# A change to a kernel

A Trainium2 kernel in raw Bass. Each change is traced through the code before it is run; then its result is given, and at the end why.

## The inputs

From the reference program:

~~~python
kernel_name = 'mk_adaln_ffn_d1_seqx_r4_66b874'
~~~

The reference program's inputs, by name, type and shape:

~~~text
x: float32 [4, 512, 512]
cond_2048: float32 [4, 512]
L0_cond_W_emb: float32 [512, 1024]
L0_cond_b_emb: float32 [1024]
L0_cond_g_norm: float32 [512]
L0_cond_W_qkv: float32 [512, 1536]
L0_cond_g_q: float32 [32]
L0_cond_g_k: float32 [32]
L0_cond_W_out: float32 [512, 512]
L0_ffn_ln1_w: float32 [512]
L0_ffn_ln2_w: float32 [512]
L0_ffn_kv_d_w: float32 [512, 128]
L0_ffn_q_d_w: float32 [512, 128]
L0_ffn_k_u_w: float32 [128, 256]
L0_ffn_v_u_w: float32 [128, 512]
L0_ffn_q_u_w: float32 [128, 256]
L0_ffn_rope_k_w: float32 [512, 256]
L0_ffn_rope_q_w: float32 [128, 256]
L0_ffn_o_w: float32 [512, 512]
L0_ffn_sh_gate: float32 [512, 256]
L0_ffn_sh_up: float32 [512, 256]
L0_ffn_sh_down: float32 [256, 512]
L0_ffn_r_gate: float32 [7, 512, 256]
L0_ffn_r_up: float32 [7, 512, 256]
L0_ffn_r_down: float32 [7, 256, 512]
L0_ffn_router_w: float32 [512, 7]
L0_ffn_router_b: float32 [7]
~~~

## The kernel

This version passes the check below. Parts that the changes do not touch are left out, as marked.

~~~python
from contextlib import ExitStack
import math
import numpy as np
import concourse.bass as bass
from concourse import mybir
F32 = mybir.dt.float32
F32R = mybir.dt.float32r
I32 = mybir.dt.int32
ALU = mybir.AluOpType
ACT = mybir.ActivationFunctionType
AX = mybir.AxisListType
P = 128
B, S, D = 4, 512, 512
NT, NC = S // P, D // P
H, DH = 16, 32
RD = DH // 2
# ... lines 17 to 20 left out
HPG, NG = P // DH, H * DH // P
SCALE = float(DH) ** -0.5
# ... lines 23 to 26 left out
XSTACK = 3 * DH
NSTK = 8
VW = DH + 1
NPR = H // 2
HALF = P // 2
OW = HALF + VW
# ... lines 33 to 57 left out
def by_turns(k, p):
    return k == NB - 1 and p >= NPR - 2
def beside_heads(k):
    i, j, after, at = k - 1, k + 1, k + 2, {}
    def put(steps, keys):
        for m, key in zip(steps, keys):
# ... lines 64 to 67 left out
    for b in (i, k):
        past = STEPS_H * (k - b)
        for p in range(NPR if b >= 0 else 0):
            if not by_turns(b, p):
                keys = [(11, ("sums", b, p))]
                if p % 2:
# ... lines 74 to 76 left out
                    keys += [(14, ("inverse", b, c)), (17, ("inverse_out", b, c)), (19, ("inverse_in", b, c)),
# ... lines 78 to 121 left out
    if k == NB - 1:
        put((63,), [("back", k, NPR - 2)])
# ... lines 124 to 141 left out
    return key[0] in ("x", "turn") and key[1] < B and key[-1] != "k"
# ... lines 143 to 149 left out
    return LAG_LO if is_plain(key) or key[0] in ("x", "turn", "kv_d", "q_d", "x2") and not is_value(key) else 0
# ... lines 151 to 160 left out
AFTER = [("back", LAST, NPR - 1), ("turn_o", LAST, NC - 1)] + [("out", LAST, t) for t in range(NT)]
# ... lines 162 to 166 left out
def head_of(p, side):
    return p // 2 * HPG + p % 2 + 2 * side
def slot_of(p, side):
    return p % 4 * 2 + side
def max_turn(M):
    p, m = divmod(M + TURN_AHEAD, STEPS_P)
    return p if m == 0 and 0 < p < NB * NPR else None
def loads_at(m):
# ... lines 175 to 177 left out
    return (q // NPR, q % NPR),
# ... lines 179 to 198 left out
LATE = range(ROUTED.stop, NTILES)
# ... lines 200 to 228 left out
    def wait_read(self, eng, m):
        m = self.item(m)
        eng.wait_ge(self.free[m % self.n], m // self.n + 1)
# ... lines 232 to 235 left out
def build(nc, x_d, cond_d, wemb_d, bemb_d, gnorm_d, wqkv_d, gq_d, gk_d, wout_d, ln1_d, ln2_d, kvd_d,
# ... lines 237 to 246 left out
    with ExitStack() as ctx:
        sem = lambda name: ctx.enter_context(nc.semaphore(name))
        psum = ctx.enter_context(nc.psum_tensor("psum", [P, 8, 512], F32))
# ... lines 250 to 269 left out
        nmax, rden = small("nmax", [P, 2, 2 * NT]), small("prob_sums", [P, HPG * NT])
# ... lines 271 to 316 left out
        raw, inv = rest("o_chunk", [P, 2, S]), rest("inverse_sums", [P, S])
        oc = at("o_by_tokens", rest.where - 4 * S, [P, NT, P])
        ev = rest("o_pair", [P, S])
# ... lines 320 to 384 left out
        sums_ld, heads_mv = [sem(f"prob_sums_loaded{i}") for i in range(2)], sem("odd_pair_moved")
        inv_ok, inv_st, inv_ld = sem("sums_inverted"), sem("inverse_sums_stored"), sem("inverse_sums_loaded")
# ... lines 387 to 390 left out
        ring = Ring("ring", sem, (0, 1), RING_NO)
# ... lines 392 to 404 left out
        routed, out_st = sem("slots_ready"), sem("output_stored")
        experts_known = sem("expert_of_tile_ready")
        sum2_ld, sum_ld = sem("second_sums_loaded"), [sem(f"sums_loaded{b}") for b in range(B)]
        late_ok, summed = sem("late_tiles_added"), sem("sums_added")
        XB, GB, HB, YB = (4, 5), (2, 3), 6, 7
        X2_SLOT, ROUTER_SLOT, CHOOSE_SLOT, COUNT_SLOT, READ_SLOT = 1, 2, 3, 5, 10
        STEP_CONST, STEP_FIRST, STEP_COUNTED, STEP_PLACED, STEP_SLOTS, STEP_CHUNK = 11, 20, 30, 42, 48, 3
        HI_EARLY = {0: ((1, 0), (1, 1)), 1: ((3, 0),), 2: ((3, 1),), 3: ((3, 2),), 4: ((2, 0),), 5: ((2, 2),), 6: ((4, 1),),
                    7: ((5, 0),), 8: ((5, 2),), 9: ((6, 1),), 11: ((0, 1),)}
        HI_LATE = {0: ((1, 2),), 4: ((2, 1),), 5: ((4, 0),), 6: ((4, 2),), 7: ((5, 1),), 8: ((6, 0),), 9: ((6, 2),),
                   10: ((0, 0),), 11: ((0, 2),)}
        TABLE_MID, TABLE_LATE = {7: (0,), 8: (2,), 9: (4,), 10: (6, 7)}, {7: (1,), 8: (3,), 9: (5,)}
        CHUNKS = 2 * B
        side = psum[:, 0, :]
        hit = side[:, 0:NT * NROUTED].rearrange("p (j n) -> p j n", n=NROUTED)
        upto_p = side[:, 160:160 + P]
        prob = side[:, 288:288 + B * NT * NE].rearrange("p (j e) -> p j e", e=NE)
        slot_e = side[:, 288:288 + B * NT * NE].rearrange("p (j e) -> p j e", e=NE)
        def step_chunk(n):
            return STEP_SLOTS + (n + 1) * STEP_CHUNK
        CONSTANTS, MEMORY = 9, 4
        def before(key, kind):
            return sum(x[0] == kind for x in IN_ORDER[:IN_ORDER.index(key)])
        W2_D, W2_KU, W2_Q, W2_VU = 0, 2048, 2304, 2816
        W2_LOADS = {41: (0, 1), 44: (2,), 49: (3, 4), 52: (5, 6)}
        W2_CUT = [(n * 512, 512) for n in range(6)] + [(3072, 256)]
        def wait_stack(eng, p):
            eng.wait_ge(stack_ld[p % 4], 96 * (p // 4 + (1 if p % 4 else 2)))
        FIRST_PARTS, FIRST_SIDE = {"k": {0: 2, 1: 2, 2: 3}, "q": {0: 0, 1: 1, 2: 0}}, {"k": 1, "q": 0}
        block = ctx.enter_context(nc.Block())
        @block.sync
        def _(sp):
            def split_no(j, g):
                return NG * j + g + 1
            def store_k(j, g):
                ring.wait_read(sp, ("turn", j, g, "k"))
                if j >= 2:
                    for a in range(2):
                        wait_stack(sp, NPR * (j - 2) + 2 * g + a)
                sp.dma_start(split_s[j % 2, g][:, 2:4], split[:, 2:4, :].bitcast(F32)).then_inc(k_st, 16)
            def store_q(j, g):
                sp.wait_ge(v_lo, VALUE_NO["turn", j, g, "q"] + 1)
                sp.dma_start(split_s[j % 2, g][:, 0:2], split[:, 0:2, :].bitcast(F32)).then_inc(q_st, 16)
            def store_part(j, n):
                c, a = PARTS[n]
                if n == 0:
                    for p in range(NPR):
                        wait_stack(sp, NPR * (j - 2) + p)
                if a < 2:
                    ring.wait_read(sp, ("part", j, n))
                else:
                    sp.wait_ge(rot_lo, 4 * (j - B) + rotary_no(c, a - 2) + 1)
                heads, rows = ((slice(8 * a, 8 * a + 8), slice(0, RD)) if a < 2 else
                               (slice(0, H), slice(RD + RD // 2 * (a - 2), RD + RD // 2 * (a - 1))))
                to = split_s[j % 2].rearrange("g (h p) c t -> (g h) p c t", p=DH)
                role = 2 * "qk".index(c)
                sp.dma_start(to[heads, rows, role:role + 2, :],
                             (split[:, 2 * a:2 * a + 2, :] if a < 2 else rotated[rotary_no(c, a - 2)][:, :, :]).bitcast(F32))\
                    .then_inc(part_st[a] if a < 2 else rot_st, 16)
            def load_pair(k, q):
                p = NPR * k + q
                if p >= 4:
                    sk.wait_full(sp, STEPS_P * (p - 4) + STEPS_P - 1)
                src = split_s[k % 2, q // 2].rearrange("(h p) c t -> p c h t", p=DH)
                heads, at_ = slice(q % 2, HPG, 2), p % 4 * 2
                for n, (stored, parts) in enumerate(((k_st, (2, 2, 3)), (q_st, (0, 1, 0)))):
                    if k < B:
                        sp.wait_ge(stored, 16 * split_no(k, q // 2))
                    else:
                        sp.wait_ge(part_st[n], 16 * 2 * (k - B + 1))
                        sp.wait_ge(rot_st, 16 * 4 * (k - B + 1))
                    for role, c in enumerate(parts):
                        sp.dma_start(stack[DH * role:DH * role + DH, 1 - n, at_:at_ + 2, :].bitcast(F32),
                                     src[:, c, heads, :]).then_inc(stack_ld[p % 4], 16)
            def place_first(c):
                for role in FIRST_PARTS[c]:
                    sp.dma_start(stack[DH * role:DH * role + DH, FIRST_SIDE[c], 0, :].bitcast(F32),
                                 split[0:DH, FIRST_PARTS[c][role], :].bitcast(F32)).then_inc(stack_ld[0], 16)
            def place_rows(p):
                ring.wait_read(sp, ("max", p))
# ... lines 485 to 504 stand in the diff
            def load_inverse(k, c):
                sp.wait_ge(inv_st, 16 * (NC * k + c + 1))
                if NC * k + c:
                    sp.wait_ge(o_div, NC * k + c)
                sp.dma_start(inv[:, :], inv_s.unsqueeze(1).broadcast_to([HPG, DH, S])).then_inc(inv_ld, 16)
            def load_x(j):
                if j:
                    ring.wait_full(sp, ("x", j - 1, NC - 1))
                if j < B:
                    src = x_d[j].rearrange("(t p) n -> p t n", p=P)
                else:
                    src = x1_s[j - B]
                    sp.wait_ge(y1_st, 16 * (j - B + 1))
                sp.dma_start(xt[:, :, :], src).then_inc(x_ld, 16)
            def store_x1(i):
                for t in (NT - 2, NT - 1):
                    ring.wait_read(sp, ("out", i, t))
                sp.dma_start(x1_s[i], yt[:, :, :]).then_inc(y1_st, 16)
            def load_x1(i):
                if i > B:
                    ring.wait_full(sp, ("x2", i - 1, NC - 1))
                    sp.wait_ge(x2_st, 16 * (i - B))
                else:
                    ring.wait_full(sp, ("out", B - 1, NT - 1))
                    sp.wait_ge(y1_st, 16 * B)
                sp.dma_start(res[:, :, :], x1_s[i - B]).then_inc(x1_ld, 16)
            def load_y(i):
                if i > B:
                    sp.wait_ge(acc_st, 16 * (i - B))
                else:
                    sp.wait_ge(y1_st, 16 * B)
                sp.dma_start(yt[:, :, :], x_d[i - B].rearrange("(t p) n -> p t n", p=P)).then_inc(r_ld, 16)
            def load_rows(i):
                if i >= 2:
                    sp.wait_ge(t_mm, i - 1)
                sp.dma_start(xg[:, i % 2, :], x2_s[rows_at(i):rows_at(i) + P, :]).then_inc(xg_ld[i % 2], 16)
            def store_acc(i):
                sp.wait_ge(acc_ok, NT * (i - B + 1))
                sp.dma_start(by_batch(acc_s)[i - B], yt[:, :, :]).then_inc(acc_st, 16)
            def store_x2(i):
                sp.wait_ge(h_n, NT * (i - B + 1))
                sp.dma_start(by_batch(x2_s)[i - B], res[:, :, :]).then_inc(x2_st, 16)
            sp.dma_start(vrow[0:16, :], cond_d.rearrange("b (c p) -> (b c) p", p=P)).then_inc(v_ld, 16)
            for row, rows, src in ((16, 8, bemb_d), (24, 4, gnorm_d), (28, 4, ln1_d)):
                sp.dma_start(vrow[row:row + rows, :], src.rearrange("(c p) -> c p", p=P)).then_inc(v_ld, 16)
            for row, src in ((32, gq_d), (33, gk_d)):
                sp.dma_start(vrow[row:row + 1, :].rearrange("a (h d) -> a h d", d=DH),
                             src.rearrange("(a d) -> a d", a=1).unsqueeze(1).broadcast_to([1, HPG, DH])).then_inc(v_ld, 16)
            load_x(0)
            for n in range(2):
                sp.dma_start(wemb[:, 2 * n:2 * n + 2, :],
                             wemb_d.rearrange("(k p) n -> p k n", p=P)[:, 2 * n:2 * n + 2]).then_inc(wemb_ld, 16)
            for c in range(NC):
                sp.dma_start(w1_raw[:, c, :], wqkv_d[c * P:(c + 1) * P, :]).then_inc(w1_ld[c // 2], 16)
            sp.dma_start(rwt[:, :, 0:NR], rw_d.rearrange("(c p) e -> p c e", p=P)).then_inc(v2_ld, 16)
            sp.dma_start(rb[:, 0:NR], rb_d.rearrange("(a e) -> a e", a=1).broadcast_to([P, NR])).then_inc(v2_ld, 16)
            sp.dma_start(o1_raw[:, :, :], wout_d.rearrange("(c p) n -> p c n", p=P)).then_inc(o1_ld, 16)
            sp.wait_ge(c_ok, CONSTANTS)
            for t_ in (acc_s, acc2_s, x2_s):
                sp.dma_start(t_[B * S:, :], oh[:, 0, :].bitcast(F32)).then_inc(spare_set, 16)
            for i in LATE:
                sp.dma_start(acc2_s[rows_at(i):rows_at(i) + P, :], oh[:, 0, :].bitcast(F32)).then_inc(spare_set, 16)
            load_x(1)
            store_k(0, 0)
            place_first("k")
            store_q(0, 0)
            place_first("q")
            load_pair(0, 1)
            store_k(0, 1)
            store_q(0, 1)
            for q in (2, 3):
                load_pair(0, q)
            w2_parts = [(0, 128, kvd_d), (128, 128, qd_d), (256, 256, rk_d), (W2_KU, 256, ku_d), (W2_Q, 256, qu_d),
                        (W2_Q + 256, 256, rq_d), (W2_VU, 512, vu_d)]
            for k in range(NB):
                i, j = k - 1, k + 1
                for m in range(STEPS_H):
# ... lines 582 to 590 stand in the diff
                    for key in BESIDE[k].get(m - 2, ()):
                        if key[0] == "turn":
                            {"k": store_k, "q": store_q}[key[3]](*key[1:3])
                        if is_plain(key):
                            store_part(*key[1:])
                    for key in BESIDE[k].get(m - 2, ()):
                        if key[0] == "rot_lo":
                            for n, part in enumerate(PARTS):
                                if part[0] == key[2] and part[1] >= 2:
                                    store_part(key[1], n)
                    if k == B - 1 and m == 2:
                        ring.wait_full(sp, ("turn", B - 1, NG - 1, "q"))
                        for n, src in enumerate((cos_d, sin_d)):
                            sp.dma_start(rope[:, n, :], src).then_inc(rope_ld, 16)
                    for next_, q in loads_at(m):
                        if k + next_ < NB and (k or m):
                            load_pair(k + next_, q)
                    if i >= B and m == 20:
                        load_y(i)
                    if B <= k < LAST and m == 61:
                        load_x1(k)
                    if m == (22 if k == 0 else 6) and k + 2 < NB:
                        load_x(k + 2)
                    if i >= 0 and phase(i) == 1 and m == (38 if k == B - 2 else 46):
                        store_x1(i)
                    if i >= 0 and phase(i) == 2 and m == 46:
                        store_acc(i)
                    if i >= 0 and phase(i) == 2 and m == 54:
                        store_x2(i)
                    if k == B - 2 and m in W2_LOADS:
                        if m == min(W2_LOADS):
                            ring.wait_full(sp, ("v", B - 1, NT - 1))
                        for n in W2_LOADS[m]:
                            to, width, src = w2_parts[n]
                            if to < W2_KU:
                                out = w2_raw[:, 0:W2_KU].rearrange("p (c n) -> p c n", c=NC)[:, :, to:to + width]
                                sp.dma_start(out, src.rearrange("(c p) n -> p c n", p=P)).then_inc(w2_ld, 16)
                            else:
                                sp.dma_start(w2_raw[:, to:to + width], src).then_inc(w2_ld, 16)
                    if k == B and m == 54:
                        ring.wait_full(sp, ("out", B - 1, NT - 1))
                        sp.dma_start(o2_raw[:, :, :], ow_d.rearrange("(c p) n -> p c n", p=P)).then_inc(o2_ld, 16)
                        sp.dma_start(ln2row[:, :], ln2_d.rearrange("(a n) -> a n", a=1).broadcast_to([P, D])).then_inc(o2_ld, 16)
                    if k == LAST and m == 44:
                        sp.wait_ge(x2_st, 16 * (B - 2))
                        for tile in range(2):
                            load_rows(tile)
                    if k == NB - 1 and m == 38:
                        ring.wait_full(sp, ("v", LAST, NT - 1))
                        for to, src in ((0, gate_d), (INNER, up_d)):
                            sp.dma_start(es_raw[:, 0:NC, to:to + INNER],
                                         src[0].rearrange("(c p) i -> p c i", p=P)).then_inc(es_ld, 16)
                        sp.dma_start(es_raw[:, NC:, :], down_d[0].rearrange("(c p) i -> p c i", p=P)).then_inc(es_ld, 16)
            load_y(LAST)
            load_x1(LAST)
            def store(i):
                sp.wait_ge(y_out, i + 1)
                sp.dma_start(acc2_s[i * P:(i + 1) * P, :], yb[:, i % 2, :]).then_inc(y_st[i % 2], 16)
            def load_expert(e):
                for at_, src in ((0, gate_d), (INNER, up_d)):
                    sp.dma_start(ew_raw[e][:, 0:NC, at_:at_ + INNER],
                                 src[1 + e].rearrange("(c p) i -> p c i", p=P)).then_inc(er_ld[e], 16)
                sp.dma_start(ew_raw[e][:, NC:, :], down_d[1 + e].rearrange("(c p) i -> p c i", p=P)).then_inc(er_ld[e], 16)
            sk.wait_full(sp, NSTEPS - 1)
            sp.wait_ge(x2_st, 16 * (B - 1))
            for i in range(2, 4):
                load_rows(i)
            load_expert(1)
            ring.wait_full(sp, ("out", LAST, NT - 1))
            load_expert(3)
            store_acc(LAST)
            store_x2(LAST)
            for s in range(NSHARED):
                if s + 4 < NSHARED:
                    if s + 4 == 3 * NT:
                        sp.wait_ge(x2_st, 16 * B)
                    load_rows(s + 4)
                store(s)
                if s == 0:
                    load_expert(2)
# ... lines 671 to 696 left out
        def _(pe):
# ... lines 698 to 706 left out
            def turn(key, src):
                ring.wait_free(pe, key)
                for t in range(NT):
                    last = nc.tensor.transpose(psum[:, ring.bank(key), t * P:(t + 1) * P], src(t), ident[:, :])
# ... lines 711 to 734 left out
            def beside(key):
# ... lines 736 to 776 left out
                elif kind == "back":
                    p, = at_
                    o.wait_read(pe, NPR * j + p)
                    ring.wait_free(pe, key)
                    for t in range(NT):
                        last = nc.tensor.transpose(psum[:, ring.bank(key), t * P:t * P + OW],
                                                   (ev if p % 2 else raw[:, p // 2 % 2, :])[0:OW, t * P:(t + 1) * P],
# ... lines 784 to 828 left out
            def scores(M):
                k, q, side, t = head_step(M)
# ... lines 831 to 834 left out
                st = stack[0:XSTACK, :, slot_of(q, side)]
# ... lines 836 to 843 left out
            def scores_t(M):
                k, q, side, t = head_step(M)
# ... lines 846 to 852 left out
                st = stack[0:XSTACK + 1, :, slot_of(q, side)]
# ... lines 854 to 858 left out
            def pv(M):
                k, q, side, t = head_step(M)
                p, at_ = M // STEPS_P, side * HALF
# ... lines 862 to 868 left out
                nc.tensor.matmul(psum[at_:at_ + VW, o.bank(p), lo:S], vals[k % 2][:, t, head_of(q, side), :], probs[:, M % NX, lo:S],
# ... lines 870 to 957 left out
            def down(i):
# ... lines 959 to 962 left out
                else:
                    o.wait_read(pe, NB * NPR - 1)
# ... lines 965 to 986 left out
            beside(("back", LAST, NPR - 1))
# ... lines 988 to 1018 left out
        def _(act):
            def copy(out, src):
                return nc.scalar.activation(out, src, ACT.Copy)
# ... lines 1022 to 1030 left out
            def beside(key):
# ... lines 1032 to 1083 left out
                elif kind == "v":
# ... lines 1085 to 1087 left out
                    ring.cleared(copy(vals[j % 2][:, t, :, 0:DH], bank_of(key).rearrange("p (h d) -> p h d", d=DH)), key)
# ... lines 1089 to 1098 left out
                elif kind == "o_split":
# ... lines 1100 to 1105 left out
                    copy(oh[:, c, :], raw[:, c % 2, :]).then_inc(o_hi, 1)
# ... lines 1107 to 1109 left out
            def place_first(c):
                for role in FIRST_PARTS[c]:
                    act.dma_start(stack[DH * role:DH * role + DH, FIRST_SIDE[c], 1, :].bitcast(F32),
                                  split[2 * DH:3 * DH, FIRST_PARTS[c][role], :].bitcast(F32)).then_inc(stack_ld[0], 16)
            def max_rows(p):
                key = ("max", p)
                ring.cleared(copy(mrow[DH * (p % 2):DH * (p % 2) + 2 * NT, :], bank_of(key)[0:2 * NT, 0:P]), key)
            def pair_out(p):
                act.wait_ge(pv_mm, STEPS_P * (p + 1))
                if p % 2:
                    act.wait_ge(sums_ld[1], 32 * (p // 2))
                    act.wait_ge(heads_mv, 32 * (p // 2))
                    to = ev
                else:
                    if p >= 4:
                        act.wait_ge(o_lo, p // 2 - 1)
                    to = raw[:, p // 2 % 2, :]
                o.cleared(copy(to[0:OW, :], psum[0:OW, o.bank(p), :]), p)
# ... lines 1128 to 1181 left out
                    if key[0] in ("wo1", "w2", "wo2", "ws"):
                        weights(key)
                    else:
                        beside(key)
            pair_out(NB * NPR - 1)
            def split_expert(e, c):
                if c == 0:
                    act.wait_ge(er_ld[e], 48)
                    if e == 0:
                        act.wait_ge(experts_known, 1)
                    if e == 2:
                        act.wait_ge(x2_st, 16 * B)
                nc.scalar.activation(erh[:, e, 2 * c:2 * c + 2, :], ew_raw[e][:, 2 * c:2 * c + 2, :],
                                     ACT.Copy).then_inc(er_hi, 1)
            def hi_of_x(i):
                act.wait_ge(t_mm, i + 1)
                if i >= 2:
                    act.wait_ge(g_mm, i - 1)
                nc.scalar.activation(xth[:, i % 2].rearrange("p c t -> p (c t)"), psum[:, XB[i % 2], :],
                                     ACT.Copy).then_inc(x_hi, 1)
            def silu(i):
                act.wait_ge(g_mm, i + 1)
                if i >= 2:
                    act.wait_ge(h_v, i - 1)
                nc.scalar.activation(sg[:, i % 2, :], psum[:, GB[i % 2], 0:INNER], ACT.Silu).then_inc(g_silu, 1)
            def hi_of_h(i):
                act.wait_ge(h_mm, i + 1)
                if i >= 2:
                    act.wait_ge(y_mm, i - 1)
                q = i % 2
                nc.scalar.activation(hth[:, q].rearrange("p n t -> p (n t)"), psum[:, HB, q * INNER:(q + 1) * INNER],
                                     ACT.Copy).then_inc(h_hi, 1)
            def shared_out(i):
                q = i % 2
                act.wait_ge(y_mm, i + 1)
                if 2 <= i < NSHARED:
                    act.wait_ge(y_st[q], 16 * (i // 2))
                to = late_y[:, LATE.index(i), :] if i in LATE else yb[:, q, :]
                nc.scalar.activation(to, psum[:, YB, :], ACT.Copy, scale=1.0 / SCALING).then_inc(y_out, 1)
            hi_of_x(0)
            hi_of_x(1)
            beside(("turn_o", LAST, NC - 1))
            silu(0)
            for t in range(NT):
                beside(("square2", LAST, t))
            for s in range(NTILES):
                hi_of_h(s)
                if s + 2 < NTILES:
                    hi_of_x(s + 2)
                if s == X2_SLOT:
                    beside(("x2", LAST, 0))
                    beside(("x2", LAST, 1))
                if s + 1 < NTILES:
                    silu(s + 1)
                if s == X2_SLOT:
                    beside(("x2", LAST, 2))
                    beside(("x2", LAST, 3))
                for e, c in HI_EARLY.get(s, ()):
                    split_expert(e, c)
                if s not in ROUTED:
                    shared_out(s)
                if s == CHOOSE_SLOT - 1:
                    act.wait_ge(lg_ok, B)
                    nc.scalar.activation(tied[:, :, :], logits[:, :, :], ACT.Exp, scale=-1.0).then_inc(g_exp, 1)
                for e, c in HI_LATE.get(s, ()):
                    split_expert(e, c)
        @block.gpsimd
        def _(pool):
            nc.gpsimd.memset(ident[:, :], 0.0).then_inc(c_ok, 1)
            nc.gpsimd.memset(vs[:, :, 0:P], 0.0).then_inc(c_ok, 1)
            nc.gpsimd.memset(causal[:, :], 0.0).then_inc(c_ok, 1)
            nc.gpsimd.memset(below[:, :], 1.0).then_inc(c_ok, 1)
            pool.wait_ge(c_ok, 4)
            nc.gpsimd.affine_select(out=ident[:, :], in_=ident[:, :], compare_op=ALU.not_equal, fill=1.0, base=0,
                                    pattern=[[-1, P]], channel_multiplier=1).then_inc(c_ok, 1)
            nc.gpsimd.affine_select(out=vs[:, 0, 0:P], in_=vs[:, 0, 0:P], compare_op=ALU.is_ge, fill=NEG, base=0,
                                    pattern=[[1, P]], channel_multiplier=-1).then_inc(c_ok, 1)
            nc.gpsimd.affine_select(out=causal[:, S - P:], in_=causal[:, S - P:], compare_op=ALU.is_ge, fill=NEG, base=0,
                                    pattern=[[-1, P]], channel_multiplier=1).then_inc(c_ok, 1)
            nc.gpsimd.affine_select(out=below[:, :], in_=below[:, :], compare_op=ALU.is_ge, fill=0.0, base=-1,
# ... lines 1262 to 1267 stand in the diff
                nc.gpsimd.tensor_tensor(out, vs[:, n % 2, :], hi.bitcast(F32), ALU.subtract).then_inc(v_lo, 1)
            def beside(key):
                kind, j, *at_ = key
                if kind == "x" and j < B:
                    c, = at_
                    lo_of_value(key, xh[:, c, :], xl[:, c, :])
                elif kind == "turn" and j < B and at_[1] == "q":
                    lo_of_value(key, split[:, 0, :], split[:, 1, :])
                elif kind == "qk" and j < B:
                    n, = at_
                    t, c = divmod(n, 2)
                    ring.wait_read(pool, key)
                    n += 2 * NT * j
                    if n >= 2:
                        pool.wait_ge(hsum, n - 1)
                    if at_[0] == 0:
# ... lines 1284 to 1289 stand in the diff
                    nc.gpsimd.tensor_tensor(ol[:, c, :], raw[:, c % 2, :], oh[:, c, :].bitcast(F32),
                                            ALU.subtract).then_inc(o_lo, 1)
                elif kind == "out" and j >= B:
                    t, = at_
                    if t == 0:
                        pool.wait_ge(r_ld, 16 * (j - B + 1))
                    ring.wait_read(pool, key)
                    nc.gpsimd.tensor_tensor(yt[:, t, :], yt[:, t, :], res[:, t, :], ALU.add).then_inc(acc_ok, 1)
            def weights(key):
                kind, n = key
                if kind == "wo1":
                    pool.wait_ge(o1_hi, n + 1)
                    nc.gpsimd.tensor_tensor(o1l[:, n, :], o1_raw[:, n, :], o1h[:, n, :].bitcast(F32),
                                            ALU.subtract).then_inc(o1_lo, 1)
                elif kind == "w2":
                    at_, width = W2_CUT[n]
                    pool.wait_ge(w2_hi, n + 1)
                    nc.gpsimd.tensor_tensor(w2l[:, at_:at_ + width], w2_raw[:, at_:at_ + width],
                                            w2h[:, at_:at_ + width].bitcast(F32), ALU.subtract).then_inc(w2_lo, 1)
                elif kind == "wo2":
                    pool.wait_ge(o2_hi, n + 1)
                    nc.gpsimd.tensor_tensor(o2l[:, n, :], o2_raw[:, n, :], o2h[:, n, :].bitcast(F32),
                                            ALU.subtract).then_inc(o2_lo, 1)
                else:
                    pool.wait_ge(es_hi, n + 1)
                    nc.gpsimd.tensor_tensor(esl[:, n, :], es_raw[:, n, :], esh[:, n, :].bitcast(F32),
                                            ALU.subtract).then_inc(es_lo, 1)
            for key in FIRST:
                beside(key)
            pool.wait_ge(o1_ld, 16)
            for n in range(NC):
                d = o1_raw[:, n, n * P:(n + 1) * P]
                nc.gpsimd.tensor_tensor(d, d, ident[:, :], ALU.add).then_inc(o1_id, 1)
            for M in range(NSTEPS):
                for key in POOL_STEPS.get(M, ()):
                    if key[0] in ("wo1", "w2", "wo2", "ws"):
                        weights(key)
                    else:
                        beside(key)
            for t in range(NT):
                beside(("out", LAST, t))
            def split_expert(e, c):
                pool.wait_ge(er_hi, 3 * EXPERT_ORDER.index(e) + c + 1)
                nc.gpsimd.tensor_tensor(erl[:, e, 2 * c:2 * c + 2, :], ew_raw[e][:, 2 * c:2 * c + 2, :],
                                        erh[:, e, 2 * c:2 * c + 2, :].bitcast(F32), ALU.subtract).then_inc(er_lo, 1)
            def gather(i):
                r = ROUTED.index(i)
                pool.wait_ge(t_mm, i - 1)
                nc.gpsimd.indirect_dma_start(xg[:, i % 2, :], None, x2_s[:, :],
                                             bass.IndirectOffsetOnAxis(ap=row_of[:, r:r + 1], axis=0))\
                    .then_inc(xg_got[i % 2], 16)
            def scatter(i):
                r = ROUTED.index(i)
                pool.wait_ge(y_out, i + 1)
                if r == 0:
                    for q in range(2):
                        pool.wait_ge(y_st[q], 16 * (NSHARED // 2))
                if r >= 2:
                    pool.wait_ge(y_added[r % 2], 16 * (r // 2))
                if r % 2 and not to_second(r):
                    pool.wait_ge(y_added[0], 16 * (r // 2 + 1))
                nc.gpsimd.indirect_dma_start((acc2_s if to_second(r) else acc_s)[:, :],
                                             bass.IndirectOffsetOnAxis(ap=row_of[:, r:r + 1], axis=0),
                                             yb[:, i % 2, :], None, compute_op=ALU.add).then_inc(y_added[r % 2], 16)
            def get_rows():
                pool.wait_ge(routed, 1)
                pool.wait_ge(x2_st, 16 * B)
                for n in range(2):
                    gather(ROUTED.start + n)
            pool.wait_ge(h_n, NT * B)
            for e, c in BY_POOL:
                if (e, c) in ((3, 2), (2, 0)):
                    pool.wait_ge(h_hi, {(3, 2): 4, (2, 0): 5}[e, c] + 1)
                if (e, c) == (2, 1):
                    pool.wait_ge(g_step, STEP_SLOTS)
                split_expert(e, c)
            get_rows()
            pool.wait_ge(acc_st, 16 * B)
            for n in range(2, 4):
                gather(ROUTED.start + n)
# ... lines 1370 to 1374 left out
        def _(dve):
# ... lines 1376 to 1401 left out
            def value(key, s1, s2):
# ... lines 1403 to 1406 left out
                src = psum[:, ring.bank(key), :]
                if s2 is None:
                    V.tensor_scalar(vs[:, n % 2, :], src, s1, None, ALU.mult).then_inc(v_ok, 1)
                else:
                    V.tensor_scalar(vs[:, n % 2, :], src, s1, s2, ALU.mult, ALU.add).then_inc(v_ok, 1)
                dve.wait_ge(v_ok, n + 1)
                dve.sem_inc(ring.free[RING_NO[key] % 2], 1)
            def beside(key):
# ... lines 1415 to 1435 left out
                elif kind == "hsum":
# ... lines 1437 to 1440 left out
                    V.tensor_reduce(ssh[:, t, c * H:(c + 1) * H], vs[:, n % 2, :].rearrange("p (h d) -> p h d", d=DH),
                                    AX.X, ALU.add).then_inc(hsum, 1)
                elif kind == "hnorm":
# ... lines 1444 to 1446 left out
                    rsqrt_part(k, ssh[:, :, :].rearrange("p t h -> p (t h)"), rsh[:, 0, :], rsh[:, 1, :], 1.0 / DH, EPS_COND)
                elif kind == "hscale":
                    g, c = at_
                    col = (D if c == "k" else 0) + g * P
                    x = qk[:, :, col:col + P].rearrange("p t (h d) -> p t h d", d=DH)
                    r = rsh[:, 0, :].rearrange("p (t x) -> p t x", t=NT)[:, :, col // DH:col // DH + HPG]
                    V.tensor_tensor(x, x, r.unsqueeze(3).broadcast_to([P, NT, HPG, DH]), ALU.mult).then_inc(h_sc, 1)
# ... lines 1454 to 1492 left out
                elif kind == "inverse":
                    c, = at_
                    for n in range(2):
                        dve.wait_ge(sums_ld[n], 32 * (NC * j + c + 1))
                    V.reciprocal(rden[:, :], rden[:, :]).then_inc(inv_ok, 1)
                elif kind == "divide":
                    c, = at_
                    dve.wait_ge(heads_mv, 32 * (NC * j + c + 1))
                    dve.wait_ge(inv_ld, 16 * (NC * j + c + 1))
                    V.tensor_tensor(raw[:, c % 2, :], raw[:, c % 2, :], inv[:, :], ALU.mult).then_inc(o_div, 1)
                elif kind == "back":
                    p, = at_
                    ring.wait_full(dve, key)
                    src = psum[:, ring.bank(key), :].rearrange("p (t a d) -> p t a d", a=2, d=HALF)
                    r = rden[:, p % 2 * 2 * NT:(p % 2 + 1) * 2 * NT].rearrange("p (t a) -> p t a", a=2)
                    link(V.reciprocal(r, src[:, :, :, DH]))
                    to = oc.rearrange("p t (a o d) -> p t a o d", o=2, d=DH)[:, :, :, p % 2]
                    ring.cleared(V.tensor_tensor(to, src[:, :, :, 0:DH], r.unsqueeze(3).broadcast_to([P, NT, 2, DH]),
# ... lines 1511 to 1560 left out
            def maximum(M):
                k, q, side, t = head_step(M)
                sq.wait_full(dve, M)
                c = side * NT + t
# ... lines 1565 to 1574 left out
            V.memset(psum[DH:HALF, o.banks[0], :], 0.0).then_inc(m_ok, 1)
# ... lines 1576 to 1660 left out
            def choose_second():
# ... lines 1662 to 1664 left out
                for d in (1, 2, 4, 8):
                    src, at_ = counts[at_], 2 if at_ == 1 else 1
                    glink(V.tensor_tensor(counts[at_][:, 8:, :], src[:, 8:, :], src[:, 8 - d:8 - d + B * NT, :], ALU.add))
                assert glink.n == STEP_COUNTED
            def weigh_and_place():
# ... lines 1670 to 1682 left out
                for d in (1, 2, 4):
                    src, at_ = ends[at_], 2 if at_ == 1 else 1
                    glink(V.tensor_tensor(ends[at_][:, 8:], src[:, 8:], src[:, 8 - d:8 - d + NE], ALU.add))
# ... lines 1686 to 1734 left out
            beside(("back", LAST, NPR - 1))
# ... lines 1736 to 1805 left out
    return tuple(np.tile(f(ang).T, (H, 1)).astype(np.float32) for f in (np.cos, np.sin))
# ... lines 1807 to 1828 left out
~~~

## The check

Each version is built for the chip and then run in the instruction-level simulator with its race detector on. The run must end, and the outputs must be finite and agree with the reference within bounds. A version can fail by a data race, a semaphore race, a deadlock, NaN or inf, wrong values, a read of memory that it has not written, or a refusal by the build. The simulator fills memory that was never written with NaN and refuses most reads of bytes that still belong to an earlier tile. The race detector takes semaphore waits and drains, with what follows from them, as order. Queue order serves between TensorE's matmuls and transposes, except in the row-tile case below; on another engine it does not order a compute instruction's write after an earlier compute instruction's read, whatever the distance. It also counts as data races, when nothing orders them, two engines on one PSUM bank and 32-partition quadrant, reads included; two matmuls from different row tiles of one tiling mode into one bank and quadrant; and two Pool instructions in which different Q7 cores both read or both write the same 16 partitions, the cores being counted from each operand's start partition. A wait on an engine's compute instruction covers its earlier compute instructions. Most reads of SBUF or PSUM bytes last written under another tensor's name are refused, padding included.

## Change 1, to the kernel above

~~~diff
--- before.py
+++ after.py
@@ -485,20 +485,6 @@
                 at_ = p % 4 * 2
                 sp.dma_start(stack[XSTACK:XSTACK + 1, 0, at_:at_ + 2, :].bitcast(F32).rearrange("a h (t c) -> a (h t) c", c=P),
                              mrow[DH * (p % 2):DH * (p % 2) + 2 * NT, :].bitcast(F32)).then_inc(rows_ld[p % 2], 16)
-            def take_sums(k, p):
-                n = NPR * k + p
-                o.wait_read(sp, n)
-                src = ev if p % 2 else raw[:, p // 2 % 2, :]
-                for side in range(2):
-                    row = HALF * side + DH
-                    to = HALF * side + DH * (p % 2)
-                    sp.dma_start(rden[to:to + DH, :], src[row:row + 1, :]).then_inc(sums_ld[p % 2], 16)
-                if p % 2:
-                    sp.wait_ge(sums_ld[0], 32 * (n // 2 + 1))
-                    for side in range(2):
-                        to = HALF * side + DH
-                        sp.dma_start(raw[to:to + DH, p // 2 % 2, :],
-                                     ev[HALF * side:HALF * side + DH, :]).then_inc(heads_mv, 16)
             def store_inverse(k, c):
                 sp.wait_ge(inv_ok, NC * k + c + 1)
                 sp.dma_start(inv_s.rearrange("h (d n) -> (h d) n", d=DH), rden[:, :]).then_inc(inv_st, 16)
@@ -582,9 +568,7 @@
                     if max_turn(k * STEPS_H + m) is not None:
                         place_rows(max_turn(k * STEPS_H + m))
                     for key in BESIDE[k].get(m, ()):
-                        if key[0] == "sums":
-                            take_sums(*key[1:])
-                        elif key[0] == "inverse_out":
+                        if key[0] == "inverse_out":
                             store_inverse(*key[1:])
                         elif key[0] == "inverse_in":
                             load_inverse(*key[1:])
@@ -1262,6 +1246,20 @@
                                     pattern=[[1, P]], channel_multiplier=-1).then_inc(c_ok, 1)
             nc.gpsimd.memset(oh[:, 0, :].bitcast(F32), 0.0).then_inc(c_ok, 1)
             pool.wait_ge(c_ok, CONSTANTS)
+            def take_sums(k, p):
+                n = NPR * k + p
+                o.wait_read(pool, n)
+                src = ev if p % 2 else raw[:, p // 2 % 2, :]
+                for side in range(2):
+                    row = HALF * side + DH
+                    to = HALF * side + DH * (p % 2)
+                    pool.dma_start(rden[to:to + DH, :], src[row:row + 1, :]).then_inc(sums_ld[p % 2], 16)
+                if p % 2:
+                    pool.wait_ge(sums_ld[0], 32 * (n // 2 + 1))
+                    for side in range(2):
+                        to = HALF * side + DH
+                        pool.dma_start(raw[to:to + DH, p // 2 % 2, :],
+                                     ev[HALF * side:HALF * side + DH, :]).then_inc(heads_mv, 16)
             def lo_of_value(key, hi, out):
                 n = VALUE_NO[key]
                 pool.wait_ge(v_hi, n + 1)
@@ -1284,6 +1282,8 @@
                         pool.wait_ge(v_lo, sum(x in VALUE_NO for x in IN_ORDER[:IN_ORDER.index(key)]))
                     src = qk[:, t, c * D:(c + 1) * D]
                     nc.gpsimd.tensor_tensor(vs[:, n % 2, :], src, src, ALU.mult).then_inc(hsq, 1)
+                elif kind == "sums":
+                    take_sums(j, *at_)
                 elif kind == "o_split":
                     c, = at_
                     pool.wait_ge(o_hi, NC * j + c + 1)
~~~

### Trace

1. The diff, hunk by hunk.
- Hunk 1 removes `take_sums` from the sync program. It touches `rden`, `ev`, `raw`, `sums_ld[0..1]` and `heads_mv`.
- Hunk 2 removes the `"sums"` branch from the sync loop. The `inverse_out` and `inverse_in` branches stay.
- Hunk 3 defines the same `take_sums` in the gpsimd program, with `pool.wait_ge` and `pool.dma_start`. Shapes, rows and increments are unchanged.
- Hunk 4 adds `elif kind == "sums": take_sums(j, *at_)` to the Pool `beside`.

2. Is the moved DMA legal? `pool.dma_start(rden[to:to + DH, :], src[row:row + 1, :])` is SBUF to SBUF in one dtype, with 32 x 512 source and destination values. `rden` is `[P, HPG * NT]`, 128 x 16, so 32 rows x 16 values are 512. No PSUM is touched. The Trainium skill's DMA page lets GpSimd issue plain copies. Increments remain 16 each. This closes.

3. Does Pool reach the new branch? Its loop takes keys from `POOL_STEPS.get(M, ())`, whose construction is left out. Pool's `beside` lets through kinds it does not handle, and the lag function ends in `else 0`, which fits a table that carries all keys. The printed lines do not settle it. If the keys were missing, `sums_ld` would stay at 0 and `inverse` would hang.

4. Semaphore values in `take_sums`. For n = 0, two DMAs bring `sums_ld[0]` to 32. For n = 1, two bring `sums_ld[1]` to 32, Pool waits `sums_ld[0]` >= 32, and two moves bring `heads_mv` to 32. For n = 2, `sums_ld[0]` goes to 64. Could chunk 1's increments help meet the chunk 0 wait of `sums_ld[0]` >= 32? Pool itself has waited for 32 before issuing n = 2, so all 32 come from chunk 0. For `sums_ld[1]`, `pair_out(3)` waits `sums_ld[1]` >= 32 and `heads_mv` >= 32 before Pool can pass `o.wait_read(pool, 3)`. A middle trip, n = 9, waits `sums_ld[0]` >= 160 after five even pairs. The counts are sound.

5. The buffers `raw` and `ev`. The head move into `raw[to:to + DH, p // 2 % 2, :]` overwrites row 32 of `raw`, which the even pair's sum DMA reads; the wait on `sums_ld[0]` covers that. The next `ev` write is in `pair_out` of the next odd p, behind `sums_ld[1]` and `heads_mv` at 32 * (p // 2). The slot of `raw` comes round after two chunks: `pair_out(4)` waits `o_lo` >= 1, which is the Pool subtraction of chunk 0. These waits stand on ACT and did not move.

6. The buffer `rden`. Its users for chunk c are:
- the sum DMAs of pairs 2c and 2c + 1;
- `V.reciprocal(rden[:, :], rden[:, :]).then_inc(inv_ok, 1)`;
- the sync DMA `sp.dma_start(inv_s..., rden[:, :]).then_inc(inv_st, 16)` behind `inv_ok` >= c + 1.

The next write is the sum DMA of pair 2c + 2, into rows 0:32 and 64:96. What orders it after the store has read `rden`?

7. Before the change, sync issued everything. The schedule puts `sums` at offset 11 of its pair, and for odd p `inverse` at 14, `inverse_out` at 17 and `inverse_in` at 19. Max turns and STEPS_H with steps up to 63 fit 8 steps per pair, so the next pair's `sums` falls at 8 + 11 = 19 on the same scale. The `put` calls for p precede those for p + 1, so `inverse_in` would come first. `load_inverse` starts with `sp.wait_ge(inv_st, 16 * (NC * k + c + 1))`. That sync wait proved the store complete before sync issued the next sum DMA.

8. After the change the next sum DMA stands in Pool's stream. For c = 0, pair 2, the Pool waits are `o.wait_read(pool, 2)`, then the DMA. The release comes from `pair_out(2)` on ACT, which waits `pv_mm` for three pairs; since p = 2 is below 4, it has no `o_lo` wait. Nothing there names `inv_st` >= 16. For c = 1, pair 4 waits `o_lo` >= 1, which proves chunk 0 divided, hence store 0 complete, but not store 1. For c = 2, pair 6 waits `o_lo` >= 2, again one chunk short.

9. Could Pool's own `o_split` of chunk c close it? That would prove `o_hi`, which follows the division, `inv_ld` and `inv_st`. But `divide` needs `inv_ld`, whose load is issued only at offset 19, the offset of the next `sums`. The DMA and the division then have to follow, so `o_split(c)` is placed after `sums` of pair 2c + 2 in any sensible reading of the schedule. Its exact step is left out.

10. Could the sync stream reach Pool indirectly through `place_rows`? That feeds the stack row for pair 2c + 2, and `max_turn` places it ahead of that pair's first step, `TURN_AHEAD` early. That is before offset 8, while `inverse_out` is at 17. So the pair's attention work does not depend on a sync instruction behind the store. Through DVE, the maxima may order the reciprocal, but DVE does not wait on `inv_st` before `divide`, whose wait is `inv_ld`. No printed path carries `inv_st` into Pool in time.

11. Does the queue itself help? The store is on the sync queue and the sum DMA on Pool's. The Trainium skill's DMA page says nothing orders DMAs across engines, and only the completion semaphore counts. The store's read of `rden` rows 0:32 and 64:96 and the next chunk's write there are unordered. The late schedule often keeps them apart in time, but between these two DMAs the detector takes only waits as order.

12. Deadlock by the new Pool stall: Pool now blocks until ACT has done `pair_out(n)`. ACT and PE wait for Pool's low parts. `sums` comes at offset 11, after the pair's 8 steps, and ACT's `o_lo` wait refers to an `o_split` two chunks back. No cycle shows, though the exact lags are left out.

13. Weighing: counts, shapes, `raw` and `ev` hold. The removed implicit order, sync's `inv_st` wait before the next sum DMA, has no counterpart on Pool, and the first exposed place is pair 2 against store 0. The forecast is a data race on `rden`; a hang from the unseen Pool table or from the new stall is the lesser possibility.

Verdict before the run: it fails with a data race (chance of passing: 10 in 100).

### Result

The version failed with a data race.

~~~text
RaceCondition: Single-core race (core 0)
WRITE(prob_sums_64) without proper synchronization with prior op READ(prob_sums_64) that updates inverse_sums_stored to 16, but this WRITE only waited on inverse_sums_stored >= 0. Both are SDMA packets (numbered per (queue, engine) ring, over the whole run, in the order their producers registered them): prior is packets on HWDGE queue of SP (qSPDynamicHW) engines 0,1,2,3,4,5,6,7,8,9,10,11,12,13,14,15 (#76 on engine 0); current is packets on SWDGE queue 0 (qPoolDynamic) engines 0,1,2,3,4,5,6,7,8,9,10,11,12,13,14,15 (#6 on engine 0): different DMA queues, and nothing but a waited semaphore order [cut]
Prior Instruction I-278 :  SP DMACopy wait:S[sums_inverted]>=1 out=[dt.float32@inverse_s_set:[[16, 128], [1, 16]]] in=[dt.float32@prob_sums_64_set:[[16, 128], [1, 16]]] queue=qSPDynamicHW mode=Copy oob_is_err=True cce_op=AluOpType.bypass single_packet=False ant_dge_precooked=True  update:S[inverse_sums_stored]+=16
Current Instruction I-14592 :  PL DMACopy wait:S[pv_free0]>=3 out=[dt.float32@prob_sums_64_set:[[16, 32], [1, 1], [1, 16]]] in=[dt.float32@o_chunk_114_set+33280:[[1024, 1], [16, 32], [1, 16]]] queue=qPoolDynamic mode=Copy oob_is_err=True cce_op=AluOpType.bypass single_packet=False ant_dge_precooked=False  update:S[prob_sums_loaded0]+=16
~~~

## Trying a fix

Step 8 found it: pair 2's write, column offset 512 of `raw`, on `qPoolDynamic` after `pv_free0` >= 3, races store 0's read (`sums_inverted` >= 1, `inverse_sums_stored` to 16). The moved `take_sums` needs `inv_st` >= 16 * (n // 2) on each even pair; odd pairs follow it.

~~~diff
--- before.py
+++ after.py
@@ -1250,4 +1250,6 @@
                 n = NPR * k + p
                 o.wait_read(pool, n)
+                if n and p % 2 == 0:
+                    pool.wait_ge(inv_st, 16 * (n // 2))
                 src = ev if p % 2 else raw[:, p // 2 % 2, :]
                 for side in range(2):
~~~

Pair 2 now waits for 16, pair 4 for 32, so every chunk's store has read `rden` before the next sums land; this also orders the next `sums_ld` increments after DVE's waits. The new risk is a cycle: Pool stalls on sync and DVE. The store at offset 17 needs only that chunk's earlier sums, and the next sums fall at 19, so a hang would need an unusual lag in the left-out Pool table. Chance of passing: 86 in 100.

The patched version passed the check.

The run confirms that the added `inv_st` wait ends the race and that the schedule still finishes; the patched version was not run on a chip. The patch cures the fault and keeps the move, at the price that Pool's later work also stands behind the store. "needs only that chunk's earlier sums" is too narrow: sync and DVE must also reach `store_inverse` and the reciprocal. The hang estimate guessed at left-out lines.

## Why change 1 failed

The Trainium skill's DMA page gives the rule: nothing orders DMAs across the 16 engines, and only a waited completion semaphore does. Before the change one sync program held both sides: `load_inverse` waited `inv_st` >= 16 * (NC * k + c + 1), likely before the next chunk's sums were issued. The change moved the writer and left that wait on sync. A chip could store sums of the next chunk as inverses (not run).

The trace in hindsight. Steps 6 to 8 decided it: `rden`, store 0 against the sum DMA of pair 2, no `inv_st` in Pool's stream.

Step 2 is false in "32 x 512 source and destination values". The source `src[row:row + 1, :]` is 1 x 512 and the destination 32 x 16, so each holds 512 values.

160 at n = 9 and `o_lo` >= 1 and 2 at pairs 4 and 6 recompute from printed lines; offset 19 takes 8 steps per pair, and the line that sets `STEPS_P` is left out.

The failing run settles step 3, since Pool did issue the sums. The patched version, with the same move, settles the hang doubt of step 12 for the simulator.

Steps 3, 7, 9, 10 and 12 leaned on left-out schedule lines.

To carry over. When a DMA writer is moved to another engine's program, list the waits that other functions of the old program made before it, such as `inv_st` in `load_inverse`, and check that the new program keeps the order each one gave after the buffer's earlier reads and writes, by the same wait or by another from which that order follows.
